# A change to a kernel

A Trainium2 kernel in Tile. Each change is traced through the code before it is run; then its result is given, and at the end why.

## The inputs

The reference program's inputs, by name, type and shape:

~~~text
L0_attn_x: float32 [16, 256, 128]
L0_attn_ln_g: float32 [128]
L0_attn_ln_b: float32 [128]
L0_attn_w_qkv: float32 [1024, 128]
L0_attn_w_out: float32 [128, 512]
L0_ffn_router_w: float32 [128, 8]
L0_ffn_router_b: float32 [8]
L0_ffn_sw1: float32 [128, 256]
L0_ffn_sb1: float32 [256]
L0_ffn_sw2: float32 [256, 128]
L0_ffn_sb2: float32 [128]
L0_ffn_rw1: float32 [8, 128, 256]
L0_ffn_rb1: float32 [8, 256]
L0_ffn_rw2: float32 [8, 256, 128]
L0_ffn_rb2: float32 [8, 128]
L1_attn_ln_w: float32 [128]
L1_attn_ln_b: float32 [128]
L1_attn_uv_w: float32 [640, 128]
L1_attn_uv_b: float32 [640]
L1_attn_gamma: float32 [2, 128]
L1_attn_beta: float32 [2, 128]
L1_attn_w: float32 [127]
L1_attn_o_w: float32 [128, 256]
L1_attn_o_b: float32 [128]
L1_ffn_gate_w: float32 [32, 128]
L1_ffn_gate_bias: float32 [32]
L1_ffn_expert_gate: float32 [32, 64, 128]
L1_ffn_expert_up: float32 [32, 64, 128]
L1_ffn_expert_down: float32 [32, 128, 64]
L1_ffn_shared_gate: float32 [128, 128]
L1_ffn_shared_up: float32 [128, 128]
L1_ffn_shared_down: float32 [128, 128]
~~~

## The kernel

This version passes the check below. Parts that the changes do not touch are left out, as marked.

~~~python
import math
from contextlib import ExitStack
import numpy as np
import concourse.bass as bass
import concourse.tile as tile
from concourse import mybir
from concourse.masks import make_identity
from concourse._compat import with_exitstack
F32 = mybir.dt.float32
I32 = mybir.dt.int32
U32 = mybir.dt.uint32
AF = mybir.ActivationFunctionType
ALU = mybir.AluOpType
AX = mybir.AxisListType
PSUM = bass.MemoryType.PSUM
P = 128
B, N, D = 16, 256, 128
T = B * N
G = 512
NG = T // G
NC = G // P
HEADS, DH = 8, 64
E0, H0 = 8, 256
E1, I1 = 32, 64
NGRP = 4
GE = E1 // NGRP
RT = 256
NT0 = 2 * T // RT + E0 - 1
W0 = 2 * H0 + 2
EPS = 1e-5
NEG = -3.4028234663852886e38
TAKEN = -(2.0 ** 127)
ROUTED = 2.5
VEC = {}
# ... lines 35 to 37 left out
NVEC = sum(k for _, k in VEC.values())
@with_exitstack
def two_layers(ctx: ExitStack, tc: tile.TileContext, a: dict, out: bass.AP):
    nc = tc.nc
    x_d = a["x"]
    const = ctx.enter_context(tc.tile_pool(name="const", bufs=1))
    keep = ctx.enter_context(tc.tile_pool(name="keep", bufs=NG))
    small = ctx.enter_context(tc.tile_pool(name="small", bufs=4))
    ps = ctx.enter_context(tc.tile_pool(name="ps", bufs=1, space=PSUM))
    rows = ctx.enter_context(tc.tile_pool(name="rows", bufs=2, space=bass.MemoryType.DRAM))
    banks = {"s": 2, "t": 2, "o": 1, "mm": 3}
    turn = [["mm"], 0]
    def bank(tag, name):
        return ps.tile([P, G], F32, tag=tag, name=name, bufs=banks[tag])
    def mm_tile(name):
        tags, n = turn
        turn[1] += 1
        return bank(tags[n % len(tags)], name)
    def acc_tile(name):
        return bank("t", name)
    def load(name, shape, src=None, eng=None, pool=const):
        t = pool.tile(shape, F32, tag=name, name=name)
        (eng or nc.scalar).dma_start(out=t, in_=a[name] if src is None else src)
        return t
    xs = []
    for g in range(NG):
        xg = const.tile([P, NC, D], F32, tag=f"x{g}", name=f"x{g}")
        xs.append(xg)
    x_r = x_d.rearrange("(g c p) d -> g p c d", p=P, c=NC)
    nc.sync.dma_start(out=xs[0], in_=x_r[0])
    vec = load("vec", [P, NVEC])
    first = ExitStack()
    w_a = first.enter_context(tc.tile_pool(name="w_a", bufs=1))
    wv = load("wv", [P, 512], pool=w_a)
    wqk = load("wqk", [P, 512], pool=w_a)
    wqks = load("wqks", [P, 512], pool=w_a)
    cosq = load("cosq", [P, N], pool=w_a, eng=nc.sync)
    sinq = load("sinq", [P, N], pool=w_a, eng=nc.sync)
    cosk = load("cosk", [P, N], pool=w_a, eng=nc.sync)
    sink = load("sink", [P, N], pool=w_a, eng=nc.sync)
    mask = load("mask", [P, 2, N], pool=w_a, eng=nc.sync)
    wo = load("wo", [P, 4, D], pool=w_a)
    rtw = load("rtw", [P, E0])
    rtb = load("rtb", [P, NC, E0], src=a["rtb"].partition_broadcast(P))
    tie0 = load("tie0", [P, E0 * E0], src=a["tie0"].partition_broadcast(P))
    for g in range(1, NG):
        nc.sync.dma_start(out=xs[g], in_=x_r[g])
    upper = load("upper", [P, P])
    steps = load("steps", [P, T // RT], src=a["steps"].partition_broadcast(P))
    tiles = load("tiles", [P, NT0], src=a["tiles"].partition_broadcast(P))
    sw1 = load("sw1", [P, H0])
    sw2 = load("sw2", [P, 2, D])
    rb2 = load("rb2", [E0, D])
    gtw = load("gtw", [P, E1])
    gtb = load("gtb", [P, NC, E1], src=a["gtb"].partition_broadcast(P))
    tieg = load("tieg", [P, NGRP * NGRP], src=a["tieg"].partition_broadcast(P))
    def col(name, i=0):
        at = VEC[name][0] + i
        return vec[:, at : at + 1]
    ident = const.tile([P, P], F32, tag="ident", name="ident")
    make_identity(nc, ident)
    mhalf = const.tile([P, NC], F32, tag="mhalf", name="mhalf")
    nc.gpsimd.memset(mhalf, -0.5)
    ones = const.tile([P, P], F32, tag="ones", name="ones")
    nc.gpsimd.memset(ones, 1.0)
    xn_all = w_a.tile([P, NG * NC, D], F32, tag="xn_all", name="xn_all")
    rk_all = const.tile([P, NG * NC, E0], F32, tag="rk_all", name="rk_all")
    pr_all = const.tile([P, NG * NC, E0], F32, tag="pr_all", name="pr_all")
    w0_all = const.tile([P, NG * NC, E0], F32, tag="w0_all", name="w0_all")
    slot_w = const.tile([P, 2, NG * NC], F32, tag="slot_w", name="slot_w")
    slot_at = const.tile([P, 2, NG * NC], U32, tag="slot_at", name="slot_at")
    tile_off = const.tile([P, NT0], I32, tag="tile_off", name="tile_off")
    x_rows = rows.tile([NT0 * RT, D], F32, tag="x_rows", name="x_rows", bufs=1)
    y_rows = rows.tile([NT0 * RT, D], F32, tag="y_rows", name="y_rows", bufs=1)
    def normalise(dst, src, name):
        st = small.tile([P, NC, 6], F32, tag="bst", name=f"bst_{name}")
        mv = small.tile([P, NC, 2], F32, tag="bmv", name=f"bmv_{name}")
        for c in range(NC):
            nc.vector.bn_stats(out=st[:, c, :], in_=src[:, c, :])
        for c in range(NC):
            nc.vector.bn_aggr(out=mv[:, c, :], in_=st[:, c, :])
        ve = small.tile([P, NC], F32, tag="bve", name=f"bve_{name}")
        nc.vector.tensor_scalar(ve, mv[:, :, 1], EPS, None, ALU.add)
        rs = small.tile([P, NC], F32, tag="brs", name=f"brs_{name}")
        nc.gpsimd.tensor_tensor(rs, ve, mhalf, ALU.pow)
        for c in range(NC):
            nc.vector.tensor_scalar(
                dst[:, c, :], src[:, c, :], mv[:, c, 0:1], rs[:, c : c + 1], ALU.subtract, ALU.mult
            )
        return mv[:, :, 1], rs
    def normalise_again(dst, src, var, rs, name):
        ve = small.tile([P, NC], F32, tag="bve2", name=f"bve2_{name}")
        nc.vector.tensor_tensor(ve, rs, rs, ALU.mult)
        nc.vector.tensor_tensor(ve, ve, var, ALU.mult)
        nc.vector.tensor_scalar(ve, ve, EPS, None, ALU.add)
        r2 = small.tile([P, NC], F32, tag="brs2", name=f"brs2_{name}")
        nc.gpsimd.tensor_tensor(r2, ve, mhalf, ALU.pow)
        for c in range(NC):
            nc.vector.tensor_scalar(dst[:, c, :], src[:, c, :], r2[:, c : c + 1], None, ALU.mult)
    def transposed(src, name):
        t = mm_tile(name)
        for c in range(NC):
            nc.tensor.transpose(t[:, c * P : (c + 1) * P], src[:, c, :], ident)
        return t
    def weights_transposed(w, n, pool, name):
        t = mm_tile(f"{name}_ps")
        for c in range(NC):
            nc.tensor.transpose(t[:n, c * P : (c + 1) * P], w[:, c, :], ident)
        s = pool.tile([n, G], F32, tag=name, name=name)
        nc.vector.tensor_copy(s, t[:n, :])
        return s
    def stored(wT, n, name):
        d = rows.tile([n, G], F32, tag=f"rows{n}", name=f"rows_{name}")
        nc.sync.dma_start(out=d, in_=wT)
        return d
    def before(rank, v, tie, n, name):
        v_o = v.unsqueeze(2).to_broadcast([P, NC, n, n])
        v_i = v.unsqueeze(3).to_broadcast([P, NC, n, n])
        gt = small.tile([P, NC, n, n], F32, tag=f"gt{n}", name=f"gt_{name}")
        eq = small.tile([P, NC, n, n], F32, tag=f"eq{n}", name=f"eq_{name}")
        nc.vector.tensor_tensor(gt, v_o, v_i, ALU.is_gt)
        nc.vector.tensor_tensor(eq, v_o, v_i, ALU.is_equal)
        nc.vector.tensor_tensor(
            eq.rearrange("p c i j -> p c (i j)"),
            eq.rearrange("p c i j -> p c (i j)"),
            tie.unsqueeze(1).to_broadcast([P, NC, n * n]),
            ALU.mult,
        )
        nc.vector.tensor_tensor(gt, gt, eq, ALU.add)
        nc.vector.tensor_reduce(rank, gt, AX.X, ALU.add)
    def route0(g, xnT):
        ps_r = mm_tile(f"rt_{g}")
        ps_r = ps_r[:, : NC * E0].rearrange("p (c e) -> p c e", e=E0)
        for c in range(NC):
            nc.tensor.matmul(ps_r[:, c, :], xnT[:, c * P : (c + 1) * P], rtw, start=True, stop=True)
        lg = small.tile([P, NC, E0], F32, tag="lg", name=f"lg_{g}")
        nc.vector.tensor_tensor(lg, ps_r, rtb, ALU.add)
        mx = small.tile([P, NC], F32, tag="rmx", name=f"rmx_{g}")
        nc.vector.tensor_reduce(mx, lg, AX.X, ALU.max)
        nc.vector.tensor_tensor(lg, lg, mx.unsqueeze(2).to_broadcast([P, NC, E0]), ALU.subtract)
        pr = pr_all[:, g * NC : (g + 1) * NC, :]
        nc.scalar.activation(pr, lg, AF.Exp)
        sm = small.tile([P, NC], F32, tag="rsm", name=f"rsm_{g}")
        nc.vector.tensor_reduce(sm, pr, AX.X, ALU.add)
        nc.vector.reciprocal(sm, sm)
        nc.vector.tensor_tensor(pr, pr, sm.unsqueeze(2).to_broadcast([P, NC, E0]), ALU.mult)
        before(rk_all[:, g * NC : (g + 1) * NC, :], pr, tie0, E0, f"r0_{g}")
    scattered = []
    def places0(wk):
        nch = NG * NC
        fl = lambda t: t.rearrange("p n e -> p (n e)")
        top, sel = (wk.tile([P, nch, E0], F32, tag=f"m{i}", name=f"m{i}", bufs=1) for i in range(2))
        nc.vector.tensor_scalar(fl(sel), fl(rk_all), 2.0, None, ALU.is_lt)
        nc.vector.tensor_scalar(fl(top), fl(rk_all), 0.0, None, ALU.is_equal)
        nc.vector.tensor_tensor(fl(w0_all), fl(sel), fl(pr_all), ALU.mult)
        acc = sel
        for i in range(5):
            k = 1 << i
            nxt = wk.tile([P, nch, E0], F32, tag=f"cum{i % 2}", name=f"cum{i}", bufs=1)
            nc.vector.tensor_copy(nxt[:, :k, :], acc[:, :k, :])
            nc.vector.tensor_tensor(nxt[:, k:, :], acc[:, k:, :], acc[:, : nch - k, :], ALU.add)
            acc = nxt
        ex = wk.tile([P, nch, E0], F32, tag="ex", name="ex", bufs=1)
        nc.vector.tensor_tensor(ex, acc, sel, ALU.subtract)
        pos_ps = mm_tile("pos_ps")[:, : nch * E0]
        nc.tensor.matmul(pos_ps, upper, fl(sel), start=True, stop=False)
        nc.tensor.matmul(pos_ps, ones, fl(ex), start=False, stop=True)
        cnt = mm_tile("cnt_ps")[:, :E0]
        nc.tensor.matmul(cnt, ones, acc[:, nch - 1, :], start=True, stop=True)
        ns = T // RT
        full = wk.tile([P, E0, ns], F32, tag="full", name="full", bufs=1)
        nc.vector.tensor_tensor(
            full, cnt.unsqueeze(2).to_broadcast([P, E0, ns]), steps.unsqueeze(1).to_broadcast([P, E0, ns]), ALU.is_gt
        )
        used = wk.tile([P, E0], F32, tag="used", name="used", bufs=1)
        nc.vector.tensor_reduce(used, full, AX.X, ALU.add)
        low = wk.tile([P, E0, E0], F32, tag="low", name="low", bufs=1)
        nc.vector.tensor_tensor(
            low, used.unsqueeze(1).to_broadcast([P, E0, E0]), tie0.rearrange("p (i j) -> p i j", j=E0), ALU.mult
        )
        begin = wk.tile([P, E0], F32, tag="begin", name="begin", bufs=1)
        nc.vector.tensor_reduce(begin, low, AX.X, ALU.add)
        row0 = wk.tile([P, E0], F32, tag="row0", name="row0", bufs=1)
        nc.vector.tensor_scalar(row0, begin, float(RT), None, ALU.mult)
        pos = wk.tile([P, nch, E0], F32, tag="pos", name="pos", bufs=1)
        nc.vector.tensor_tensor(
            pos, pos_ps.rearrange("p (n e) -> p n e", e=E0), row0.unsqueeze(1).to_broadcast([P, nch, E0]), ALU.add
        )
        nc.vector.tensor_tensor(fl(sel), fl(sel), fl(top), ALU.subtract)
        for s, m in enumerate((top, sel)):
            at = wk.tile([P, nch, E0], F32, tag="at", name=f"at{s}", bufs=1)
            nc.vector.tensor_tensor(at, m, pos, ALU.mult)
            atr = wk.tile([P, nch], F32, tag="atr", name=f"atr{s}", bufs=1)
            nc.vector.tensor_reduce(atr, at, AX.X, ALU.add)
            nc.vector.tensor_copy(slot_at[:, s, :], atr)
        for s, m in enumerate((top, sel)):
            nc.vector.tensor_tensor(m, m, pr_all, ALU.mult)
            nc.vector.tensor_reduce(slot_w[:, s, :], m, AX.X, ALU.add)
        le = wk.tile([P, NT0, E0], F32, tag="le", name="le", bufs=1)
        nc.vector.tensor_tensor(
            le, begin.unsqueeze(1).to_broadcast([P, NT0, E0]), tiles.unsqueeze(2).to_broadcast([P, NT0, E0]), ALU.is_le
        )
        ex_t = wk.tile([P, NT0], F32, tag="ex_t", name="ex_t", bufs=1)
        nc.vector.tensor_reduce(ex_t, le, AX.X, ALU.add)
        nc.vector.tensor_scalar(ex_t, ex_t, -1.0, None, ALU.add)
        off = wk.tile([P, NT0], F32, tag="off", name="off", bufs=1)
        nc.vector.tensor_scalar(off, ex_t, float(P), None, ALU.mult)
        nc.vector.tensor_copy(tile_off, off)
    def scatter0(chunks, behind):
        with tc.issue_after(behind.ins):
            for n in chunks:
                for s in range(2):
                    ins = nc.gpsimd.indirect_dma_start(
                        out=x_rows, out_offset=bass.IndirectOffsetOnAxis(ap=slot_at[:, s, n : n + 1], axis=0),
                        in_=xn_all[:, n, :], in_offset=None, bounds_check=NT0 * RT - 1, oob_is_err=True,
                    )
                    if scattered:
                        tc.declare_no_dep(ins.ins, group="places", reason="no two of them write the same row")
                    tc.add_to_no_dep_group("places", ins.ins)
                    scattered.append(ins)
    yTs, xnTs, again = [], [], {}
    with first as pa:
        wk = pa.enter_context(tc.tile_pool(name="wkA", bufs=2))
        gate = [None]
        def routed(g):
            with tc.issue_after(gate[0].ins) if gate[0] is not None else ExitStack():
                xn = xn_all[:, g * NC : (g + 1) * NC, :]
                again[g] = normalise(xn, xs[g], f"a{g}")
            t = transposed(xn, f"xnT_{g}")
            xnT = keep.tile([P, G], F32, tag="xnT", name=f"xnTs_{g}")
            nc.scalar.copy(xnT, t)
            route0(g, xnT)
            xnTs.append(xnT)
        xhTs0, vs, oTs, heads = {}, {}, {}, {}
        def prepare(g):
            xh = wk.tile([P, NC, D], F32, tag="xh", name=f"xh_{g}", bufs=1)
            normalise_again(xh, xn_all[:, g * NC : (g + 1) * NC, :], *again[g], f"b{g}")
            t = transposed(xh, f"xhT_{g}")
            xhT = wk.tile([P, G], F32, tag="xhT", name=f"xhTs_{g}")
            nc.scalar.activation(xhT, t, AF.Identity, bias=col("ln_b"), scale=col("ln_g"))
            xhTs0[g] = xhT
            vs[g] = wk.tile([P, NC, 512], F32, tag="v", name=f"v_{g}")
        def values(g, c):
            pv = mm_tile(f"pv_{g}_{c}")
            nc.tensor.matmul(pv, xhTs0[g][:, c * P : (c + 1) * P], wv, start=True, stop=True)
            nc.scalar.copy(vs[g][:, c, :], pv)
        def over(t):
            return t.unsqueeze(1).to_broadcast([P, 2, N])
        last_add = [None]
        def rotated(n):
            g, hp = divmod(n, 4)
            h = slice(hp * P, (hp + 1) * P)
            pq = mm_tile(f"pq_{g}_{hp}")
            nc.tensor.matmul(pq, wqk[:, h], xhTs0[g], start=True, stop=True)
            pw = mm_tile(f"pw_{g}_{hp}")
            nc.tensor.matmul(pw, wqks[:, h], xhTs0[g], start=True, stop=True)
            got = []
            for what, cs, sn in (("q", cosq, sinq), ("k", cosk, sink)):
                r = wk.tile([P, 2, N], F32, tag=f"rot{what}", name=f"{what}_{g}_{hp}", bufs=3)
                s = wk.tile([P, 2, N], F32, tag="rots", name=f"s{what}_{g}_{hp}", bufs=3)
                nc.vector.tensor_tensor(r, pq.rearrange("p (b n) -> p b n", n=N), over(cs), ALU.mult)
                nc.vector.tensor_tensor(s, pw.rearrange("p (b n) -> p b n", n=N), over(sn), ALU.mult)
                last_add[0] = nc.gpsimd.tensor_tensor(r, r, s, ALU.add)
                got.append(r)
            heads[n] = got
        def scores(s):
            q, k = heads[s // 2]
            b = s % 2
            pr = wk.tile([P, 2, 2, N], F32, tag="pr", name=f"p_{s}", bufs=4)
            mx = small.tile([P, 4], F32, tag="amx", name=f"mx_{s}")
            nm = small.tile([P, 4], F32, tag="anm", name=f"nm_{s}")
            sm = small.tile([P, 4], F32, tag="asm", name=f"sm_{s}")
            sp = [bank("s", f"s_{s}_{h}").rearrange("p (i j) -> p i j", j=N) for h in range(2)]
            for i in range(2):
                for h in range(2):
                    rows = slice(h * DH, (h + 1) * DH)
                    nc.tensor.matmul(
                        sp[h][:, i, :], q[rows, b, i * P : (i + 1) * P], k[rows, b, :], start=True, stop=True
                    )
            for h in range(2):
                for i in range(2):
                    nc.vector.tensor_tensor_reduce(
                        out=pr[:, h, i, :], in0=sp[h][:, i, :], in1=mask[:, i, :], scale=1.0, scalar=NEG,
                        op0=ALU.add, op1=ALU.max, accum_out=mx[:, 2 * h + i : 2 * h + i + 1],
                    )
                gate[0] = nc.vector.tensor_scalar(nm[:, 2 * h : 2 * h + 2], mx[:, 2 * h : 2 * h + 2], -1.0, None, ALU.mult)
            for h in range(2):
                for i in range(2):
                    row = pr[:, h, i, :]
                    n = 2 * h + i
                    nc.scalar.activation(
                        row, row, AF.Exp, bias=nm[:, n : n + 1], scale=1.0, accum_out=sm[:, n : n + 1]
                    )
            nc.vector.reciprocal(sm, sm)
            for h in range(2):
                for i in range(2):
                    row = pr[:, h, i, :]
                    nc.vector.tensor_scalar(row, row, sm[:, 2 * h + i : 2 * h + i + 1], None, ALU.mult)
            return pr
        def turned0(s, pr):
            pT = wk.tile([P, 2, 2, N], F32, tag="pT", name=f"pT_{s}")
            for h in range(2):
                tp = bank("t", f"t_{s}_{h}")
                for j in range(2):
                    for i in range(2):
                        at = j * N + i * P
                        nc.tensor.transpose(tp[:, at : at + P], pr[:, h, i, j * P : (j + 1) * P], ident)
                nc.scalar.copy(pT[:, h].rearrange("p j i -> p (j i)"), tp)
            return pT
        def attended(s, pT):
            g, (hp, b) = s // 8, divmod(s % 8, 2)
            if s % 8 == 0:
                oTs[g] = wk.tile([P, 4, G], F32, tag="oT", name=f"oT_{g}")
            op = bank("o", f"o_{s}")[:, :N]
            for j in range(2):
                for h in range(2):
                    nc.tensor.matmul(
                        op[h * DH : (h + 1) * DH, :],
                        vs[g][:, 2 * b + j, (2 * hp + h) * DH : (2 * hp + h + 1) * DH],
                        pT[:, h, j, :], start=(j == 0), stop=(j == 1),
                    )
            nc.scalar.copy(oTs[g][:, hp, b * N : (b + 1) * N], op)
        def project(g):
            oT = oTs.pop(g)
            yp = mm_tile(f"y0_{g}")
            for hp in range(4):
                nc.tensor.matmul(yp, wo[:, hp, :], oT[:, hp, :], start=(hp == 0), stop=(hp == 3))
            yT = keep.tile([P, G], F32, tag="yT", name=f"yT_{g}")
            nc.scalar.activation(yT, yp, AF.Identity, bias=col("sb2"))
            yTs.append(yT)
        NS = NG * 8
        state = {}
        with tc.manual_schedule(engines={mybir.EngineType.PE}):
            routed(0)
            prepare(0)
            rotated(0)
            for c in range(NC):
                values(0, c)
            for s in range(-2, NS):
                g, r = divmod(s, 8)
                if s >= 0:
                    pT = turned0(s, state.pop(s))
                if s + 2 < NS:
                    state[s + 2] = scores(s + 2)
                if s >= 0:
                    attended(s, pT)
                if s % 2 == 0 and s // 2 + 2 < NS // 2:
                    rotated(s // 2 + 2)
                if s < 0:
                    continue
                if r == 0 and g > 0:
                    project(g - 1)
                if r in (1, 4) and len(xnTs) < NG:
                    routed(len(xnTs))
                if r == 2 and g + 1 < NG:
                    prepare(g + 1)
                if r in (3, 5, 6, 7) and g + 1 < NG:
                    values(g + 1, (3, 5, 6, 7).index(r))
                if s == 8:
                    zero = w_a.tile([P, 2 * D], F32, tag="zero", name="zero")
                    with tc.issue_after(last_add[0].ins):
                        nc.gpsimd.memset(zero, 0.0)
                    x_r0 = x_rows.rearrange("(t p c) d -> p t (c d)", p=P, c=2)
                    nc.sync.dma_start(out=x_r0, in_=zero.unsqueeze(1).to_broadcast([P, NT0, 2 * D]))
                if s == 33:
                    places0(wk)
                if 40 <= s < 56 and s % 2 == 0:
                    at = 2 * (s - 40)
                    scatter0(range(at, at + 4), last_add[0])
            project(NG - 1)
    turn[0] = ["mm", "s", "mm", "o", "mm", "s"]
    late = ctx.enter_context(tc.tile_pool(name="late", bufs=1))
    spread = ctx.enter_context(tc.tile_pool(name="spread", bufs=4))
# ... lines 411 to 413 left out
    uvs = load("uvs", [P, P], pool=late, eng=nc.sync)
    vb = load("vb", [P, 256], src=a["vb"].partition_broadcast(P), pool=late, eng=nc.sync)
    cosr = load("cosr", [P, N], pool=late, eng=nc.sync)
    sinr = load("sinr", [P, N], pool=late, eng=nc.sync)
# ... lines 418 to 422 left out
    with ExitStack() as pb:
        wk = pb.enter_context(tc.tile_pool(name="wkB", bufs=2))
        def shared0(g):
            wT = weights_transposed(w0_all[:, g * NC : (g + 1) * NC], E0, wk, "wT0")
            yp = acc_tile(f"y1_{g}")
            nc.tensor.matmul(yp, rb2, wT, start=True, stop=False)
            for c in range(2):
                hp = mm_tile(f"hs_{g}_{c}")
                nc.tensor.matmul(hp, sw1[:, c * P : (c + 1) * P], xnTs[g], start=True, stop=True)
                h = wk.tile([P, G], F32, tag="hs", name=f"hss_{g}_{c}", bufs=4)
                nc.scalar.activation(h, hp, AF.Gelu, bias=col("sb1", c))
                nc.tensor.matmul(yp, sw2[:, c, :], h, start=False, stop=(c == 1))
            nc.vector.tensor_tensor(yTs[g], yTs[g], yp, ALU.add)
        xr = x_rows.rearrange("(t c p) d -> t p c d", p=P, c=2)
        yr = y_rows.rearrange("(t c p) d -> t p c d", p=P, c=2)
        offs = {}
        def fetched(t):
            if t % 8 == 0:
                n = min(8, NT0 - t)
                got = nc.values_load_multi_w_load_instructions(
                    tile_off[0:1, t : t + n], engines=[mybir.EngineType.SP], min_val=0, max_val=(E0 - 1) * P,
                    skip_runtime_bounds_check_because="a count of comparisons, from 0 to 7, times 128",
                )[1]
                for i in range(n):
                    offs[t + i] = got[i]
            we = wk.tile([P, W0], F32, tag="we", name=f"we_{t}", bufs=6)
            nc.sync.dma_start(out=we, in_=a["ex0"][bass.ds(offs[t], P), :])
            xt = wk.tile([P, 2, D], F32, tag="xt", name=f"xt_{t}", bufs=6)
            ins = nc.sync.dma_start(out=xt, in_=xr[t])
            for sc in scattered:
                tc.add_manual_dep(
# ... lines 454 to 457 left out
        def turned(t, we, xt):
            tp = mm_tile(f"xtT_{t}")[:, :RT]
            for c in range(2):
                nc.tensor.transpose(tp[:, c * P : (c + 1) * P], xt[:, c, :], ident)
            xT = wk.tile([P, RT], F32, tag="xT", name=f"xT_{t}", bufs=4)
            nc.vector.tensor_copy(xT, tp)
            return we, xT
        def hidden(t, we, xT):
            hp = mm_tile(f"h0_{t}").rearrange("p (c t) -> p c t", t=RT)
            h = wk.tile([P, 2, RT], F32, tag="h", name=f"h0s_{t}", bufs=4)
            for c in range(2):
                nc.tensor.matmul(hp[:, c, :], we[:, c * P : (c + 1) * P], xT, start=True, stop=True)
            for c in range(2):
                at = 2 * H0 + c
                nc.scalar.activation(h[:, c, :], hp[:, c, :], AF.Gelu, bias=we[:, at : at + 1])
            return we, h
        def down(t, we, h):
            yp = mm_tile(f"yr_{t}")[:, : 2 * D].rearrange("p (c d) -> p c d", d=D)
            for ch in range(2):
                for c in range(2):
                    nc.tensor.matmul(
                        yp[:, ch, :], h[:, c, ch * P : (ch + 1) * P], we[:, H0 + c * D : H0 + (c + 1) * D],
                        start=(c == 0), stop=(c == 1),
                    )
            y = wk.tile([P, 2, D], F32, tag="yt", name=f"yt_{t}", bufs=4)
            nc.vector.tensor_copy(y, yp)
            nc.sync.dma_start(out=yr[t], in_=y)
        for g in range(NG):
            shared0(g)
        stage = [fetched, turned, hidden, down]
        at = [0, 4, 5, 6]
        state = {}
        for t in range(NT0 + at[-1]):
            for f, d in zip(stage, at):
                i = t - d
                if 0 <= i < NT0:
                    state[i] = f(i, *state.get(i, ()))
        eg = load("eg", [P, E1 // 2, P], pool=late, eng=nc.sync)
        eu = load("eu", [P, E1 // 2, P], pool=late, eng=nc.sync)
        ed = load("ed", [P, E1 // 2, D], pool=late, eng=nc.sync)
    with ExitStack() as pc:
        wk = pc.enter_context(tc.tile_pool(name="wkC", bufs=2))
        xn1Ts, xhTs, scs = {}, {}, {}
        def finish0(g):
            yg = wk.tile([P, NC * 2, D], F32, tag="yg", name=f"yg_{g}", bufs=1)
            for c in range(NC):
                for s in range(2):
                    nc.gpsimd.indirect_dma_start(
                        out=yg[:, 2 * c + s, :], out_offset=None, in_=y_rows,
                        in_offset=bass.IndirectOffsetOnAxis(
                            ap=slot_at[:, s, g * NC + c : g * NC + c + 1], axis=0
                        ),
                        bounds_check=NT0 * RT - 1, oob_is_err=True,
                    )
            yield
            t = transposed(yTs[g].rearrange("p (c t) -> p c t", t=P), f"yt_{g}")
            nc.vector.tensor_tensor(xs[g], xs[g], t.rearrange("p (c d) -> p c d", d=D), ALU.add)
            for c in range(NC):
                for s in range(2):
                    nc.vector.scalar_tensor_tensor(
                        xs[g][:, c, :], yg[:, 2 * c + s, :], slot_w[:, s, g * NC + c : g * NC + c + 1],
                        xs[g][:, c, :], ALU.mult, ALU.add,
                    )
            yield
            xn = wk.tile([P, NC, D], F32, tag="xn", name=f"xn1_{g}")
            again = normalise(xn, xs[g], f"c{g}")
            nc.gpsimd.tensor_tensor(xs[g], xs[g], xn, ALU.add)
            t = transposed(xn, f"xn1T_{g}")
            xnT = wk.tile([P, G], F32, tag="xn1T", name=f"xn1Ts_{g}")
            nc.scalar.copy(xnT, t)
            xn1Ts[g] = xnT
            yield
            xh = wk.tile([P, NC, D], F32, tag="xh", name=f"xh1_{g}")
            normalise_again(xh, xn, *again, f"d{g}")
            t = transposed(xh, f"xh1T_{g}")
            xhT = wk.tile([P, G], F32, tag="xh1T", name=f"xh1Ts_{g}")
            nc.scalar.activation(xhT, t, AF.Identity, bias=col("ln_b1"), scale=col("ln_w1"))
            xhTs[g] = xhT
            yield
            gl = mm_tile(f"gl_{g}")
            for c in range(NC):
                nc.tensor.matmul(
                    gl[:, c * E1 : (c + 1) * E1], xnT[:, c * P : (c + 1) * P], gtw, start=True, stop=True
                )
            sc = wk.tile([P, NC, E1], F32, tag="sc", name=f"sc_{g}")
            nc.scalar.activation(sc.rearrange("p c e -> p (c e)"), gl[:, : NC * E1], AF.Sigmoid)
            scs[g] = sc
            yield
        def route1(g):
            sc = scs[g]
            ch = small.tile([P, NC, E1], F32, tag="ch", name=f"ch_{g}")
            nc.vector.tensor_tensor(ch, sc, gtb, ALU.add)
            t8 = small.tile([P, NC * NGRP, 8], F32, tag="t8", name=f"t8_{g}")
            chg = ch.rearrange("p c (q e) -> p (c q) e", e=GE)
            for n in range(NC * NGRP):
                nc.vector.max(out=t8[:, n, :], in_=chg[:, n, :])
            gs = small.tile([P, NC, NGRP], F32, tag="gsum", name=f"gs_{g}")
            nc.vector.tensor_tensor(gs.rearrange("p c q -> p (c q)"), t8[:, :, 0], t8[:, :, 1], ALU.add)
            rk = small.tile([P, NC, NGRP], F32, tag="grk", name=f"grk_{g}")
            before(rk, gs, tieg, NGRP, f"r1_{g}")
            nc.vector.tensor_scalar(rk, rk, 2.0, None, ALU.is_lt)
            nc.vector.tensor_tensor(
                chg, chg, rk.rearrange("p c q -> p (c q)").unsqueeze(2).to_broadcast([P, NC * NGRP, GE]), ALU.mult
            )
            nc.vector.tensor_scalar(ch, ch, 0.0, None, ALU.add)
            m8 = small.tile([P, NC, 8], F32, tag="m8", name=f"m8_{g}")
            rp = small.tile([P, NC, E1], F32, tag="rp", name=f"rp_{g}")
# ... lines 565 to 570 left out
            w = small.tile([P, NC, E1], F32, tag="w1", name=f"w1_{g}")
            nc.vector.scalar_tensor_tensor(w, rp, TAKEN, sc, ALU.is_equal, ALU.mult)
            sm = small.tile([P, NC], F32, tag="wsm", name=f"wsm_{g}")
# ... lines 574 to 581 left out
            for q in range(E1 // 4):
                bc = spread.tile([P, 2, G], F32, tag="bc", name=f"bc1_{g}_{q}")
# ... lines 584 to 590 left out
        def gau(g, zp):
            xhT = xhTs[g]
            u = wk.tile([P, 2, G], F32, tag="u", name=f"u_{g}", bufs=1)
            base = []
            for what, w, b in (("b", uvb, col("bb")), ("s", uvs, col("bsb"))):
                pb_ = mm_tile(f"pb{what}_{g}")
                nc.tensor.matmul(pb_, w, xhT, start=True, stop=True)
                t = wk.tile([P, G], F32, tag=f"base{what}", name=f"base{what}_{g}", bufs=1)
                nc.scalar.activation(t, pb_, AF.Silu, bias=b)
                base.append(t)
            v = wk.tile([P, NC, 256], F32, tag="v1", name=f"v1_{g}")
# ... lines 602 to 614 left out
            for n in range(2):
                r = wk.tile([P, 2, N], F32, tag=f"r1{n}", name=f"r1{n}_{g}")
                s = wk.tile([P, 2, N], F32, tag="r1s", name=f"r1s{n}_{g}")
# ... lines 618 to 625 left out
            gated = wk.tile([P, 2, G], F32, tag="gated", name=f"gated_{g}")
            yield
            kerns = []
            for b in range(2):
# ... lines 630 to 634 left out
                kn = wk.tile([P, 2, N], F32, tag="kn", name=f"kn_{g}_{b}")
# ... lines 636 to 656 left out
        def finish1(g, zp):
            z = wk.tile([P, G], F32, tag="z", name=f"z_{g}", bufs=1)
            nc.scalar.activation(z, zp, AF.Identity, bias=col("ob"))
            t = transposed(z.rearrange("p (c t) -> p c t", t=P), f"zt_{g}")
            o = wk.tile([P, NC, D], F32, tag="o", name=f"out_{g}")
            nc.vector.tensor_tensor(o, xs[g], t.rearrange("p (c d) -> p c d", d=D), ALU.add)
            nc.sync.dma_start(out=out.rearrange("(g c p) d -> g p c d", p=P, c=NC)[g], in_=o)
        last = None
        for _ in finish0(0):
            pass
        wT = None
        for g in range(NG):
# ... lines 669 to 678 left out
            for n in range(-1, E1 // 2):
# ... lines 680 to 684 left out
                h = wk.tile([P, G], F32, tag="h1", name=f"h1_{g}_{n}", bufs=4)
# ... lines 686 to 706 left out
def _tables():
# ... lines 708 to 713 left out
    scale = sbase[None, :] ** ((t[:, None] - 192.0) / 64.0)
    def rows(m):
        return np.ascontiguousarray(np.tile(m.T, (4, 1)).astype(f))
# ... lines 717 to 727 left out
    c["cosr"] = np.tile(np.cos(ang).T, (2, 1)).astype(f)
# ... lines 729 to 734 left out
def _laid_out(v):
# ... lines 736 to 743 left out
    d["rtb"] = np.tile(v["L0_ffn_router_b"], (NC, 1))
# ... lines 745 to 751 left out
    def swap(m):
        return np.concatenate([m[64:], m[:64]])
# ... lines 754 to 762 left out
    d["gtb"] = np.tile(v["L1_ffn_gate_bias"], (NC, 1))
    for n, src in (("eg", "expert_gate"), ("eu", "expert_up")):
# ... lines 765 to 768 left out
    ga, be = v["L1_attn_gamma"], v["L1_attn_beta"]
# ... lines 770 to 778 left out
def kernel(**inputs):
# ... lines 780 to 784 left out
    for name, m in arrays.items():
        given[f"in_{name}_dram"] = m
        args[name] = nc.dram_tensor(f"in_{name}_dram", m.shape, mybir.dt.from_np(m.dtype), kind="ExternalInput").ap()
    got = nc.dram_tensor("out_0_dram", (T, D), F32, kind="ExternalOutput").ap()
# ... lines 789 to 793 left out
~~~

## The check

Each version is built for the chip and then run in the instruction-level simulator with its race detector on. The run must end, and the outputs must be finite and agree with the reference within bounds. A version can fail by a data race, a semaphore race, a deadlock, NaN or inf, wrong values, a read of memory that it has not written, or a refusal by the build. The simulator fills memory that was never written with NaN and refuses most reads of bytes that still belong to an earlier tile. Tile gives a tile its slot at its first write; tiles of one tag take their slots in the order in which the code first writes them, while other ready work may be reordered; a deadlock over slots is found when the kernel is built.

## Change 1, to the kernel above

~~~diff
--- before.py
+++ after.py
@@ -170,6 +170,7 @@
         ps_r = ps_r[:, : NC * E0].rearrange("p (c e) -> p c e", e=E0)
         for c in range(NC):
             nc.tensor.matmul(ps_r[:, c, :], xnT[:, c * P : (c + 1) * P], rtw, start=True, stop=True)
+        yield
         lg = small.tile([P, NC, E0], F32, tag="lg", name=f"lg_{g}")
         nc.vector.tensor_tensor(lg, ps_r, rtb, ALU.add)
         mx = small.tile([P, NC], F32, tag="rmx", name=f"rmx_{g}")
@@ -177,11 +178,13 @@
         nc.vector.tensor_tensor(lg, lg, mx.unsqueeze(2).to_broadcast([P, NC, E0]), ALU.subtract)
         pr = pr_all[:, g * NC : (g + 1) * NC, :]
         nc.scalar.activation(pr, lg, AF.Exp)
+        yield
         sm = small.tile([P, NC], F32, tag="rsm", name=f"rsm_{g}")
         nc.vector.tensor_reduce(sm, pr, AX.X, ALU.add)
         nc.vector.reciprocal(sm, sm)
         nc.vector.tensor_tensor(pr, pr, sm.unsqueeze(2).to_broadcast([P, NC, E0]), ALU.mult)
         before(rk_all[:, g * NC : (g + 1) * NC, :], pr, tie0, E0, f"r0_{g}")
+        yield
     scattered = []
     def places0(wk):
         nch = NG * NC
@@ -243,47 +246,47 @@
         off = wk.tile([P, NT0], F32, tag="off", name="off", bufs=1)
         nc.vector.tensor_scalar(off, ex_t, float(P), None, ALU.mult)
         nc.vector.tensor_copy(tile_off, off)
-    def scatter0(chunks, behind):
-        with tc.issue_after(behind.ins):
-            for n in chunks:
-                for s in range(2):
-                    ins = nc.gpsimd.indirect_dma_start(
-                        out=x_rows, out_offset=bass.IndirectOffsetOnAxis(ap=slot_at[:, s, n : n + 1], axis=0),
-                        in_=xn_all[:, n, :], in_offset=None, bounds_check=NT0 * RT - 1, oob_is_err=True,
-                    )
-                    if scattered:
-                        tc.declare_no_dep(ins.ins, group="places", reason="no two of them write the same row")
-                    tc.add_to_no_dep_group("places", ins.ins)
-                    scattered.append(ins)
+    def scatter0(n):
+        for s in range(2):
+            ins = nc.gpsimd.indirect_dma_start(
+                out=x_rows, out_offset=bass.IndirectOffsetOnAxis(ap=slot_at[:, s, n : n + 1], axis=0),
+                in_=xn_all[:, n, :], in_offset=None, bounds_check=NT0 * RT - 1, oob_is_err=True,
+            )
+            if scattered:
+                tc.declare_no_dep(ins.ins, group="places", reason="no two of them write the same row")
+            tc.add_to_no_dep_group("places", ins.ins)
+            scattered.append(ins)
     yTs, xnTs, again = [], [], {}
     with first as pa:
         wk = pa.enter_context(tc.tile_pool(name="wkA", bufs=2))
-        gate = [None]
         def routed(g):
-            with tc.issue_after(gate[0].ins) if gate[0] is not None else ExitStack():
-                xn = xn_all[:, g * NC : (g + 1) * NC, :]
-                again[g] = normalise(xn, xs[g], f"a{g}")
+            xn = xn_all[:, g * NC : (g + 1) * NC, :]
+            again[g] = normalise(xn, xs[g], f"a{g}")
+            yield
             t = transposed(xn, f"xnT_{g}")
             xnT = keep.tile([P, G], F32, tag="xnT", name=f"xnTs_{g}")
             nc.scalar.copy(xnT, t)
-            route0(g, xnT)
             xnTs.append(xnT)
+            yield
+            yield from route0(g, xnT)
         xhTs0, vs, oTs, heads = {}, {}, {}, {}
         def prepare(g):
-            xh = wk.tile([P, NC, D], F32, tag="xh", name=f"xh_{g}", bufs=1)
+            xh = wk.tile([P, NC, D], F32, tag="xh", name=f"xh_{g}")
             normalise_again(xh, xn_all[:, g * NC : (g + 1) * NC, :], *again[g], f"b{g}")
+            yield
             t = transposed(xh, f"xhT_{g}")
             xhT = wk.tile([P, G], F32, tag="xhT", name=f"xhTs_{g}")
             nc.scalar.activation(xhT, t, AF.Identity, bias=col("ln_b"), scale=col("ln_g"))
             xhTs0[g] = xhT
             vs[g] = wk.tile([P, NC, 512], F32, tag="v", name=f"v_{g}")
+            yield
         def values(g, c):
             pv = mm_tile(f"pv_{g}_{c}")
             nc.tensor.matmul(pv, xhTs0[g][:, c * P : (c + 1) * P], wv, start=True, stop=True)
-            nc.scalar.copy(vs[g][:, c, :], pv)
+            later.append(lambda: nc.scalar.copy(vs[g][:, c, :], pv))
         def over(t):
             return t.unsqueeze(1).to_broadcast([P, 2, N])
-        last_add = [None]
+        later, turning = [], []
         def rotated(n):
             g, hp = divmod(n, 4)
             h = slice(hp * P, (hp + 1) * P)
@@ -291,22 +294,21 @@
             nc.tensor.matmul(pq, wqk[:, h], xhTs0[g], start=True, stop=True)
             pw = mm_tile(f"pw_{g}_{hp}")
             nc.tensor.matmul(pw, wqks[:, h], xhTs0[g], start=True, stop=True)
-            got = []
-            for what, cs, sn in (("q", cosq, sinq), ("k", cosk, sink)):
+            heads[n] = got = []
+            def half(what, cs, sn):
                 r = wk.tile([P, 2, N], F32, tag=f"rot{what}", name=f"{what}_{g}_{hp}", bufs=3)
                 s = wk.tile([P, 2, N], F32, tag="rots", name=f"s{what}_{g}_{hp}", bufs=3)
                 nc.vector.tensor_tensor(r, pq.rearrange("p (b n) -> p b n", n=N), over(cs), ALU.mult)
                 nc.vector.tensor_tensor(s, pw.rearrange("p (b n) -> p b n", n=N), over(sn), ALU.mult)
-                last_add[0] = nc.gpsimd.tensor_tensor(r, r, s, ALU.add)
+                nc.gpsimd.tensor_tensor(r, r, s, ALU.add)
                 got.append(r)
-            heads[n] = got
+            turning.extend((lambda: half("q", cosq, sinq), lambda: half("k", cosk, sink)))
         def scores(s):
             q, k = heads[s // 2]
             b = s % 2
-            pr = wk.tile([P, 2, 2, N], F32, tag="pr", name=f"p_{s}", bufs=4)
+            pr = wk.tile([P, 2, 2, N], F32, tag="pr", name=f"p_{s}", bufs=3)
             mx = small.tile([P, 4], F32, tag="amx", name=f"mx_{s}")
             nm = small.tile([P, 4], F32, tag="anm", name=f"nm_{s}")
-            sm = small.tile([P, 4], F32, tag="asm", name=f"sm_{s}")
             sp = [bank("s", f"s_{s}_{h}").rearrange("p (i j) -> p i j", j=N) for h in range(2)]
             for i in range(2):
                 for h in range(2):
@@ -320,29 +322,35 @@
                         out=pr[:, h, i, :], in0=sp[h][:, i, :], in1=mask[:, i, :], scale=1.0, scalar=NEG,
                         op0=ALU.add, op1=ALU.max, accum_out=mx[:, 2 * h + i : 2 * h + i + 1],
                     )
-                gate[0] = nc.vector.tensor_scalar(nm[:, 2 * h : 2 * h + 2], mx[:, 2 * h : 2 * h + 2], -1.0, None, ALU.mult)
-            for h in range(2):
-                for i in range(2):
-                    row = pr[:, h, i, :]
-                    n = 2 * h + i
-                    nc.scalar.activation(
-                        row, row, AF.Exp, bias=nm[:, n : n + 1], scale=1.0, accum_out=sm[:, n : n + 1]
-                    )
+                nc.vector.tensor_scalar(nm[:, 2 * h : 2 * h + 2], mx[:, 2 * h : 2 * h + 2], -1.0, None, ALU.mult)
+            return pr, nm
+        def exponentials(s, pr, nm):
+            sm = small.tile([P, 4], F32, tag="asm", name=f"sm_{s}")
+            for n in range(4):
+                row = pr[:, n // 2, n % 2, :]
+                nc.scalar.activation(
+                    row, row, AF.Exp, bias=nm[:, n : n + 1], scale=1.0, accum_out=sm[:, n : n + 1]
+                )
+            return sm
+        def divided(s, pr, sm):
             nc.vector.reciprocal(sm, sm)
-            for h in range(2):
-                for i in range(2):
-                    row = pr[:, h, i, :]
-                    nc.vector.tensor_scalar(row, row, sm[:, 2 * h + i : 2 * h + i + 1], None, ALU.mult)
-            return pr
+            for n in range(4):
+                row = pr[:, n // 2, n % 2, :]
+                nc.vector.tensor_scalar(row, row, sm[:, n : n + 1], None, ALU.mult)
         def turned0(s, pr):
-            pT = wk.tile([P, 2, 2, N], F32, tag="pT", name=f"pT_{s}")
+            tps = []
             for h in range(2):
                 tp = bank("t", f"t_{s}_{h}")
                 for j in range(2):
                     for i in range(2):
                         at = j * N + i * P
                         nc.tensor.transpose(tp[:, at : at + P], pr[:, h, i, j * P : (j + 1) * P], ident)
-                nc.scalar.copy(pT[:, h].rearrange("p j i -> p (j i)"), tp)
+                tps.append(tp)
+            return tps
+        def evicted(s, tps):
+            pT = wk.tile([P, 2, 2, N], F32, tag="pT", name=f"pT_{s}")
+            for h in range(2):
+                nc.scalar.copy(pT[:, h].rearrange("p j i -> p (j i)"), tps[h])
             return pT
         def attended(s, pT):
             g, (hp, b) = s // 8, divmod(s % 8, 2)
@@ -366,44 +374,77 @@
             nc.scalar.activation(yT, yp, AF.Identity, bias=col("sb2"))
             yTs.append(yT)
         NS = NG * 8
-        state = {}
-        with tc.manual_schedule(engines={mybir.EngineType.PE}):
-            routed(0)
-            prepare(0)
+        sc, pTs, sms = {}, {}, {}
+        order = mybir.EngineType
+        with tc.manual_schedule(engines={order.PE, order.DVE, order.Activation, order.Pool}):
+            routing = {g: routed(g) for g in range(NG)}
+            preparing = {g: prepare(g) for g in range(NG)}
+            def step(gens, g, n=1):
+                if 0 <= g < NG:
+                    for _ in range(n):
+                        next(gens[g], None)
+            step(routing, 0)
+            step(preparing, 0, 2)
             rotated(0)
+            for f in turning:
+                f()
+            turning.clear()
+            step(routing, 0, 2)
+            step(routing, 1)
+            step(preparing, 1)
             for c in range(NC):
                 values(0, c)
-            for s in range(-2, NS):
+            for f in later:
+                f()
+            later.clear()
+            step(routing, 0, 2)
+            step(routing, 1)
+            rotated(1)
+            for s in range(-2, NS + 1):
                 g, r = divmod(s, 8)
-                if s >= 0:
-                    pT = turned0(s, state.pop(s))
+                if 0 <= s < NS:
+                    tps = turned0(s, sc.pop(s)[0])
+                if 0 <= s + 1 < NS:
+                    sms[s + 1] = exponentials(s + 1, *sc[s + 1])
+                if 0 <= s < NS:
+                    pTs[s] = evicted(s, tps)
+                for f in later:
+                    f()
+                later.clear()
+                if turning:
+                    turning.pop(0)()
                 if s + 2 < NS:
-                    state[s + 2] = scores(s + 2)
-                if s >= 0:
-                    attended(s, pT)
-                if s % 2 == 0 and s // 2 + 2 < NS // 2:
-                    rotated(s // 2 + 2)
+                    sc[s + 2] = scores(s + 2)
+                if s >= 1:
+                    attended(s - 1, pTs.pop(s - 1))
+                if turning:
+                    turning.pop(0)()
+                if 0 <= s + 1 < NS:
+                    divided(s + 1, sc[s + 1][0], sms.pop(s + 1))
+                if s % 2 and 2 <= (s + 5) // 2 < NS // 2:
+                    rotated((s + 5) // 2)
                 if s < 0:
+                    step(routing, 1, 2)
                     continue
-                if r == 0 and g > 0:
+                if r == 0:
+                    step(preparing, g + 1)
+                if r == 2 and g:
                     project(g - 1)
-                if r in (1, 4) and len(xnTs) < NG:
-                    routed(len(xnTs))
-                if r == 2 and g + 1 < NG:
-                    prepare(g + 1)
-                if r in (3, 5, 6, 7) and g + 1 < NG:
-                    values(g + 1, (3, 5, 6, 7).index(r))
-                if s == 8:
+                if r in (4, 6) and g + 1 < NG:
+                    values(g + 1, r - 4)
+                    values(g + 1, r - 3)
+                if r == 6:
+                    step(preparing, g + 2)
+                step(routing, 2 * g + 2 + r // 4, (1, 1, 1, 2)[r % 4])
+                if s == 10:
                     zero = w_a.tile([P, 2 * D], F32, tag="zero", name="zero")
-                    with tc.issue_after(last_add[0].ins):
-                        nc.gpsimd.memset(zero, 0.0)
+                    nc.gpsimd.memset(zero, 0.0)
                     x_r0 = x_rows.rearrange("(t p c) d -> p t (c d)", p=P, c=2)
                     nc.sync.dma_start(out=x_r0, in_=zero.unsqueeze(1).to_broadcast([P, NT0, 2 * D]))
-                if s == 33:
+                if s == 29:
                     places0(wk)
-                if 40 <= s < 56 and s % 2 == 0:
-                    at = 2 * (s - 40)
-                    scatter0(range(at, at + 4), last_add[0])
+                if 30 <= s < 62:
+                    scatter0(s - 30)
             project(NG - 1)
     turn[0] = ["mm", "s", "mm", "o", "mm", "s"]
     late = ctx.enter_context(tc.tile_pool(name="late", bufs=1))
~~~

### Trace

1. The diff, hunk by hunk.
 - `route0` gains three `yield`s: after the matmuls into `ps_r` (tag `mm`), after the Exp, and at the end.
 - `scatter0(n)` loses `issue_after` and handles one chunk.
 - `routed` and `prepare` become generators. `gate` goes. `xh` goes from 1 to the pool's 2 buffers.
 - `values` defers its ScalarE copy to `later`. `rotated` defers its two `half` bodies (VectorE multiplies, Pool add) to `turning`.
 - `scores` is split into `scores`, `exponentials` and `divided`. `pr` goes from 4 to 3 buffers.
 - `turned0` is split into PE transposes (tag `t`) and `evicted`.
 - The driver loop is new, runs to `NS` inclusive, and `manual_schedule` now names PE, DVE, Activation and Pool. `places0` moves from s=33 to s=29, the zero fill from 8 to 10, the scatters to 30..61.

2. Generator counts. `routed` needs five `next` calls to get through `before`. Group 0 gets 1+2+2. Group 1 gets 1+1 before the loop, then 2 at s=-2 and 2 at s=-1. For s>=0, `(1, 1, 1, 2)[r % 4]` gives five per four trips to group `2 * g + 2 + r // 4`: groups 2 and 3 over s=0..7, 6 and 7 over s=16..23. At s=24 the index is 8 and `if 0 <= g < NG` stops it. So `rk_all` and `pr_all` are complete in program order by s=23, ahead of `places0` at 29.

3. Preparing. Group 1's first part is issued before the loop and its second at s=0. Group 2 runs at s=6 and s=8; group 7 at s=46 and s=48. `again[g]` must exist first: `normalise(2)` is at s=0, `normalise(7)` at s=20, so it does. The tiles `bmv` and `brs` have 4 buffers. `normalise(7)` needs those of group 3, last read by `normalise_again(3)` at s=14, so they are free. Group 6 at s=16 needs group 2's, read at s=6. Nothing stalls here.

4. Heads. `rotated(n)` is at s=2n-5 and both halves at s=2n-4; `scores(2n)` is at s=2n-2. For n=4: 3, 4 and 6, with `xhTs0[1]` made at s=0. The `rotq` slot for n needs head n-3, last read by `scores(2n-5)` at s=2n-7. The last is n=31 at s=57, with halves at 58 and `scores(62)` at 60. The lists hold both operands before `q, k = heads[s // 2]`.

5. Softmax buffers. `scores(s+2)` at trip s writes the third `pr` after p_{s-1}, whose last reader is `turned0(s-1)`, one trip earlier. `pT_s` reuses pT_{s-2}, read by `attended(s-2)` at trip s-1. The `t` banks wait for `evicted(s-1)`, the `o` bank for the previous copy, the `s` banks for the previous trip's reduces. `divided(s+1)` precedes `turned0(s+1)`. At s=64 only `attended(63)` runs, then `project(7)`. These all point back to earlier issue places.

6. The `mm` tag has three buffers (`"mm": 3`), and `turn` is `["mm"]` during this phase. Can a PE write wait on a reader that its own engine's order places behind something needing that write? First trips: xhT_0 is #0, pq/pw of n=0 #1 and #2, xnT_0 #3, rt_0 #4, the four `pv` #5 to #8. #7 waits at worst for rt_0, whose reader `lg` is issued later in the code, but on VectorE, behind only `normalise(1)` and the first part of `prepare(1)`. Neither needs #7. #8 waits at worst for the copy of an earlier `pv` on ScalarE, which needs nothing of #8. That stretch drains.

7. Middle trips. s=3: pq/pw of n=4 are #20 and #21, after rt_2 as #19; `lg` of group 2 follows on VectorE and reads #19, already written. s=4 runs both halves of n=4 before `values(1, 0)` and `values(1, 1)`, #22 and #23. s=5: #24 and #25, then xnT_3 as #26, waiting for the copy of #23 made early in s=5. s=10: the halves of n=7 come first, then `project(0)` as #36 and rt_4 as #37. In each case VectorE's next instruction reads a bank already obtainable.

8. Trip s=29 (g=3, r=5). At s=28 `values(4, 0)` and `values(4, 1)` were issued; their copies run from `later` early in s=29. `turning` is empty at both pops, since n=16's halves went out at s=28. Then `if s % 2 and 2 <= (s + 5) // 2 < NS // 2: rotated((s + 5) // 2)` calls `rotated(17)`, taking two `mm` banks for pq and pw. Its only readers, the two `half` lambdas, now sit in `turning` and are popped at s=30. `step(routing, 8, ...)` does nothing. Next, `if s == 29: places0(wk)`.

9. `places0` asks for two more: `pos_ps = mm_tile("pos_ps")` and `cnt = mm_tile("cnt_ps")`. `pos_ps` takes the third bank once pv_4_1 is copied. All three banks are then held by pq_4_1, pw_4_1 and pos_ps. `cnt` needs one released.
 - pq and pw are released by the halves of n=17, VectorE instructions issued at s=30.
 - pos_ps is released by `nc.vector.tensor_tensor(pos, pos_ps..., row0...)`. `row0` comes from `begin`, from `low`, from `used`, from `full`, and `full` reads `cnt`.

10. Could VectorE run the halves first? `order.DVE` is now in `manual_schedule`, so VectorE follows the written order, in which `full` stands before the halves at s=30. The Trainium skill's tensor-engine page also states that the VectorE queue is strict FIFO. So `full` waits for `cnt`'s matmul, the matmul for a bank, and each bank for a VectorE instruction placed behind `full`. In the old code only PE was ordered by hand, so the rotation multiplies could go ahead of `full` on VectorE. Nothing else frees an `mm` bank: `turn[0]` widens to `s` and `o` only after the loop. The cycle closes for every timing.

11. Remaining places. Scatters run n=0..31 with both slots, 64 in all as before; `slot_at` is written by `places0` at s=29, and the zero fill at s=10 writes the same `x_rows`. SBUF use falls: `pr` gives back 4 KiB per partition and `xh` takes 2 KiB. No new operand type appears, and Pool still touches no PSUM operand. The left-out lines of `fetched` and `kernel` do not bear on the cycle.

12. Weighing. The only fault found is the slot cycle at s=29: `rotated(17)` parks two of three `mm` banks with readers deferred past `places0`, which needs two banks together. It does not depend on timing and would be met while slots are given out, before any values exist. The forecast is a deadlock, most likely reported by the build.

Verdict before the run: it deadlocks (chance of passing: 5 in 100).

### Result

The version deadlocked.

~~~text
DeadlockException: Deadlock detected!
Tile cnt_ps_2329 (needed by I-2330, InstMatmult from kernel.py::209) is waiting for a slot of tag 'mm' of pool 'ps' (bufs=3); all of that tag's slots are held by pos_ps_2326, pq_4_1_2300, pw_4_1_2302.
If the tiles on a line above must be live at the same time, raise bufs= for their tag or give some of them another tag.
  line 830, in kernel: with tile.TileContext(nc) as tc:
~~~

## Trying a fix

Step 9 found this fault: `cnt_ps_2329` finds all 3 `mm` slots held by `pos_ps_2326`, `pq_4_1_2300` and `pw_4_1_2302`. The repair must issue `places0` while no deferred reader holds a bank, so it moves ahead of `rotated(17)`; at s=30 the deferred `values` copies would hold two.

~~~diff
--- before.py
+++ after.py
@@ -422,4 +422,6 @@
                 if 0 <= s + 1 < NS:
                     divided(s + 1, sc[s + 1][0], sms.pop(s + 1))
+                if s == 29:
+                    places0(wk)
                 if s % 2 and 2 <= (s + 5) // 2 < NS // 2:
                     rotated((s + 5) // 2)
@@ -442,6 +444,4 @@
                     x_r0 = x_rows.rearrange("(t p c) d -> p t (c d)", p=P, c=2)
                     nc.sync.dma_start(out=x_r0, in_=zero.unsqueeze(1).to_broadcast([P, NT0, 2 * D]))
-                if s == 29:
-                    places0(wk)
                 if 30 <= s < 62:
                     scatter0(s - 30)
~~~

Early in trip 29 the copies of `pv_4_0` and `pv_4_1` are issued, so `pos_ps` and `cnt` take two banks whose readers, `full` and `pos`, follow at once. `rotated(17)` then waits only on VectorE work placed ahead of it. Routing ended at s=23, and no tile is added. The other trips leave at least one bank obtainable by count. The remaining risk is a race or stall that the early deadlock hid. Chance of passing: 88 in 100.

The patched version passed the check.

The run confirms that `places0` issued ahead of `rotated(17)` ends the deadlock and that the check passes; the patched version was not run on a chip. It cures the fault for the check. "`rotated(17)` then waits only on VectorE work" is too narrow: a bank it takes may be one that ScalarE's copy of `pv_4_1` empties. PE now meets the rotation's matmuls after those of `places0`. The try's "while no deferred reader holds a bank" is too strict: `places0` needs two of the three banks, so one bank with a deferred reader would leave it enough. Popping both halves out of `turning` between `rotated(17)` and `places0` would also serve, untested.

## Why change 1 failed

The rule, which the code and the message bear out: a tile needs a slot of its tag, so on engines held to written order, no tile may wait for a slot while all of that tag's slots are held by tiles whose readers stand behind an instruction that needs that same tile.

The passing kernel kept to it because `rotated` wrote its multiplies at once. The last rotation before `places0` there was n=18 at s=32, with `places0` at s=33.

On a chip. The build stops while the instructions are being ordered, so no program exists and nothing reaches a chip.

The trace in hindsight. Steps 8 to 10 decided it: step 8 puts the rotation's readers at s=30, step 9 finds the holders, and step 10 closes the cycle through VectorE's written order.

Step 8 is false in "`step(routing, 8, ...)` does nothing" as to the number: at s=29, r=5 and g=3 give `2 * g + 2 + r // 4` = 9, and the call with 9 does nothing.

Step 10 is false in crediting the passing kernel's safety to PE alone being ordered by hand: its multiplies are written inside `rotated`, before `places0`, so they needed no overtaking.

The first run settled that the build stops at `cnt`. The patched version's pass shows that no second fault which the check can find lay behind it.

To carry over. When readers of a tile are deferred into a list and the engines follow written order, count at every later allocation of that tag which slots still have undrained readers, above all where one block needs two slots before it frees either.
